# A change to a kernel

A Trainium2 kernel in raw Bass. Each change is traced through the code before it is run; then its result is given, and at the end why.

## The inputs

From the reference program:

~~~python
kernel_name = 'mk_adj_preln_d4_adj_r2_a666d0'
~~~

The reference program's inputs, by name, type and shape:

~~~text
x: float32 [4096, 128]
adj: float32 [4096, 4096]
L0_gnn_kernel: float32 [128, 128]
L0_gnn_bias: float32 [128]
L1_gnn_W1: float32 [128, 128]
L1_gnn_b1: float32 [128]
L1_gnn_W2: float32 [128, 128]
L1_gnn_b2: float32 [128]
L2_gnn_weight: float32 [3, 128, 128]
L2_gnn_bias: float32 [128]
L3_gnn_weight: float32 [128, 128]
~~~

## The kernel

This version passes the check below.

~~~python
from contextlib import ExitStack
import numpy as np
import concourse.bass as bass
from concourse import mybir
F32 = mybir.dt.float32
F32R = mybir.dt.float32r
ACT = mybir.ActivationFunctionType
ALU = mybir.AluOpType
N = 4096
P = 128
BANK = 512
SEG = 1024
SEGS = N // SEG
TILES = N // P
SUB = SEG // P
PRODUCTS = 6
EPS = 1e-5
WEIGHTS = 7
BIASES = 4
RESIDENT = [15, 31]
RAW = 5
SPLIT = 4
STREAMED = [j for j in range(TILES) if j not in RESIDENT]
LOADS = len(STREAMED) // RAW
assert len(STREAMED) % RAW == 0 and TILES % SPLIT == 0
SUMMED = {0: (4, 22, 24, 26, 29), 1: (20, 21, 23, 27, 30), 2: (1, 6, 10, 15, 19),
          4: (8, 13, 16, 18, 25, 28, 31), 5: (0, 2, 3, 5, 7, 9, 11, 12, 14, 17)}
SUMMED_BY_PE = (2, 5, 7, 11)
assert sorted(sum(SUMMED.values(), ())) == list(range(TILES))
START = -1
NORMED = (START, 0, 2, 4)
PLAIN = (1, 3)
NORM = [("center", 7), ("square", 11), ("variance", 14), ("weight", 14), ("deviation", 19),
        ("inverse_deviation", 20), ("scale", 20), ("split_high", 22), ("split_low", 23)]
WEIGHT_ONLY = [("evacuate", 4), ("weight", 7), ("split_high", 11), ("split_low", 12)]
STEPS = {
    0: [("evacuate", 4), ("residual", 5)] + NORM,
    1: WEIGHT_ONLY,
    2: [("evacuate", 4), ("residual", 5)] + NORM
       + [("diagonal", 21), ("broadcast", 24), ("normed", 29)],
    3: WEIGHT_ONLY,
    4: [("residual", 5)] + NORM,
    5: [("divide", 3)],
}
START_STEPS = [("center", 0), ("square", 1), ("variance", 3), ("weight", 3), ("deviation", 4),
               ("inverse_deviation", 5), ("scale", 5), ("split_high", 6), ("split_low", 7)]
OWN_STEPS = {
    2: [("degree", 26), ("keep_degree", 31)],
    5: [("merge", 16), ("degree", 20), ("inverse_degree", 25), ("spread_degree", 27),
        ("copy_degree", 31)],
}
def steps_after(p, q, j):
    first = isinstance(q, int)
    if p == 0 and first:
        quarter = j // SUB + 1
        steps = [(s, START, quarter) for s, at in START_STEPS if at == j % SUB and quarter < SEGS]
    else:
        kind, done = (p - 1, SEGS - 1) if first else (p, q - 1)
        steps = [(s, kind, done) for s, at in STEPS[kind] if at == j]
    return steps + [(s, p, q) for s, at in OWN_STEPS.get(p, []) if at == j]
def added_by_dve(p, first):
    return [j for j in SUMMED.get(p, ()) if first or p < PRODUCTS - 1 or j not in SUMMED_BY_PE]
def epilogues_before(kinds, kind):
    return SEGS * sum(k in kinds for k in range(START, kind))
def build(nc, adj_tiles, x_t, weights, biases, out_t):
    ctx = ExitStack()
    with ctx:
        def sbuf(name, shape, dtype=F32):
            return ctx.enter_context(nc.sbuf_tensor(name, shape, dtype))
        def psum(name, shape):
            return ctx.enter_context(nc.psum_tensor(name, shape, F32))
        def semaphore(name):
            return ctx.enter_context(nc.semaphore(name))
        g_high = [sbuf(f"g_high{i}", [P, N], F32R) for i in range(2)]
        g_low = [sbuf(f"g_low{i}", [P, N], F32R) for i in range(2)]
        x = sbuf("x", [P, N])
        h2 = sbuf("h2", [P, N])
        sums = sbuf("sums", [P, SEG])
        kept = sbuf("kept", [P, len(RESIDENT), N])
        raw = sbuf("raw", [P, RAW, SEG])
        a_high = sbuf("a_high", [P, SPLIT, SEG], F32R)
        a_low = sbuf("a_low", [P, SPLIT, SEG], F32R)
        scratch = sbuf("scratch", [P, SEG])
        squares = sbuf("squares", [P, SEG])
        h = sbuf("h", [P, SEG])
        w = sbuf("w", [P, WEIGHTS, P])
        w_next = sbuf("w_next", [P, 2, P])
        b = sbuf("b", [P, BIASES])
        identity = sbuf("identity", [P, P])
        identity_r = sbuf("identity_r", [P, P], F32R)
        centering = sbuf("centering", [P, P])
        ones = sbuf("ones", [P, P])
        average = sbuf("average", [P, 1])
        eps = sbuf("eps", [P, 1])
        std = sbuf("std", [P, SUB])
        rstd = sbuf("rstd", [P, SUB])
        degrees = sbuf("degrees", [P, SEGS * SUB])
        inverse = sbuf("inverse", [P, SUB])
        acc = psum("acc", [P, 2, SEG])
        centered = psum("centered", [P, SEG])
        g_psum = psum("g_psum", [P, SEG])
        raw_loaded = [semaphore(f"raw_loaded{i}") for i in range(RAW)]
        kept_loaded = [semaphore(f"kept_loaded{i}") for i in range(len(RESIDENT))]
        x_loaded = [semaphore(f"x_loaded{i}") for i in range(SEGS)]
        small_loaded = semaphore("small_loaded")
        zeroed = semaphore("zeroed")
        identity_made = semaphore("identity_made")
        constants_made = semaphore("constants_made")
        high_ready = semaphore("high_ready")
        low_ready = semaphore("low_ready")
        tile_added = semaphore("tile_added")
        tile_used = semaphore("tile_used")
        evacuated = semaphore("evacuated")
        x_ready = semaphore("x_ready")
        center_done = semaphore("center_done")
        square_ready = semaphore("square_ready")
        relu_ready = semaphore("relu_ready")
        variance_done = semaphore("variance_done")
        std_ready = semaphore("std_ready")
        rstd_ready = semaphore("rstd_ready")
        weight_done = semaphore("weight_done")
        scaled = semaphore("scaled")
        g_high_ready = semaphore("g_high_ready")
        g_ready = semaphore("g_ready")
        diagonal_ready = semaphore("diagonal_ready")
        broadcast_done = semaphore("broadcast_done")
        h2_ready = semaphore("h2_ready")
        h2_used = semaphore("h2_used")
        merged = semaphore("merged")
        degree_done = semaphore("degree_done")
        degree_kept = semaphore("degree_kept")
        degree_summed = semaphore("degree_summed")
        inverse_ready = semaphore("inverse_ready")
        inverse_diagonal = semaphore("inverse_diagonal")
        spread_done = semaphore("spread_done")
        spread_ready = semaphore("spread_ready")
        divided = semaphore("divided")
        out_ready = semaphore("out_ready")
        out_stored = semaphore("out_stored")
        W0, W1, W2, K0, K1, K2, W3 = (w[:, i, :] for i in range(7))
        TWICE_K2, K0_LESS_K2 = w_next[:, 0, :], w_next[:, 1, :]
        WEIGHT = {START: W0, 0: W1, 1: W2, 2: TWICE_K2, 3: identity[:], 4: W3}
        def columns(tensor, q, first=0, size=SEG):
            return tensor[:, bass.ds(q * SEG + first, size)]
        def each_sub(ap):
            return ap.rearrange("p (s f) -> p s f", s=SUB)
        def spread(column):
            return column.unsqueeze(2).broadcast_to([P, SUB, P])
        def tile_count(p, q, j):
            return (p * SEGS + q) * TILES + j + 1
        def added_count(p, q, j):
            if j < 0 and isinstance(q, int):
                p, q, j = p - 1, SEGS - 1, j + TILES
                first = False
            elif j < 0:
                later = sum(i > j + TILES for i in added_by_dve(p, False))
                assert later == sum(i > j + TILES for i in added_by_dve(p, True))
                return added_count(p, q, 0) - (0 in added_by_dve(p, False)) - later
            else:
                first = isinstance(q, int)
            before = sum(len(added_by_dve(i, True)) + (SEGS - 1) * len(added_by_dve(i, False))
                         for i in range(p))
            if not first:
                before += len(added_by_dve(p, True)) + (q - 1) * len(added_by_dve(p, False))
            return before + sum(i <= j for i in added_by_dve(p, first))
        def run_segments(engine, segment):
            for p in range(PRODUCTS):
                segment(p, 0)
                with engine.Fori(1, SEGS) as q:
                    segment(p, q)
        block = ctx.enter_context(nc.Block())
        @block.sync
        def _(sp):
            def segment(p, q):
                first = isinstance(q, int)
                for j in range(TILES):
                    source = adj_tiles[bass.ds(q * TILES + j, 1), :, :].rearrange("t p c -> (t p) c")
                    if j in RESIDENT:
                        if p == 0:
                            r = RESIDENT.index(j)
                            sp.dma_start(columns(kept[:, r, :], q), source).then_inc(kept_loaded[r], 16)
                        continue
                    k = STREAMED.index(j)
                    if p or not first or k >= RAW:
                        before = STREAMED[k - RAW] - (TILES if k < RAW else 0)
                        owner = p - 1 if k < RAW and first else p
                        owner_first = k >= RAW if first else False
                        if before % TILES in added_by_dve(owner, owner_first):
                            sp.wait_ge(tile_added, added_count(p, q, before))
                        else:
                            sp.wait_ge(low_ready, tile_count(p, q, before))
                    sp.dma_start(raw[:, k % RAW, :], source).then_inc(raw_loaded[k % RAW], 16)
            sp.dma_start(columns(x, 0), columns(x_t, 0)).then_inc(x_loaded[0], 16)
            run_segments(sp, segment)
        @block.gpsimd
        def _(pool):
            nc.gpsimd.memset(identity[:], 0.0).then_inc(zeroed, 1)
            pool.wait_ge(zeroed, 1)
            nc.gpsimd.affine_select(out=identity[:], in_=identity[:], compare_op=ALU.not_equal,
                                    fill=1.0, base=0, pattern=[[-1, P]],
                                    channel_multiplier=1).then_inc(identity_made, 1)
            with pool.Fori(0, SEGS) as q:
                pool.wait_ge(out_ready, q + 1)
                pool.dma_start(columns(out_t, q), columns(x, q)).then_inc(out_stored, 16)
                pool.wait_ge(out_stored, (q + 1) * 16)
        def tile_of(p, q, j):
            if j in RESIDENT:
                return kept[:, RESIDENT.index(j), bass.ds(q * SEG, SEG)]
            return raw[:, STREAMED.index(j) % RAW, :]
        @block.scalar
        def _(act):
            act.dma_start(w[:], weights).then_inc(small_loaded, 16)
            act.dma_start(b[:], biases).then_inc(small_loaded, 16)
            for q in range(1, SEGS):
                act.dma_start(columns(x, q), columns(x_t, q)).then_inc(x_loaded[q], 16)
            act.wait_ge(constants_made, 1)
            def evacuate(kind, q):
                act.wait_ge(tile_used, tile_count(kind, q, TILES - 1))
                y = acc[:, q % 2, :]
                if kind == 3:
                    step = nc.scalar.activation(h[:], y, ACT.Copy)
                else:
                    bias = b[:, kind:kind + 1]
                    step = nc.scalar.activation(h[:] if kind == 1 else scratch[:], y, ACT.Relu, bias=bias)
                step.then_inc(evacuated, 1)
            def square(kind, q):
                e = epilogues_before(NORMED, kind) + q
                act.wait_ge(center_done, e + 1)
                nc.scalar.activation(squares[:], centered[:], ACT.Square).then_inc(square_ready, 1)
                nc.scalar.activation(h[:], centered[:], ACT.Relu).then_inc(relu_ready, 1)
            def deviation(kind, q):
                e = epilogues_before(NORMED, kind) + q
                act.wait_ge(variance_done, e + 1)
                nc.scalar.activation(std[:], centered[:, 0:SUB], ACT.Sqrt,
                                     bias=eps[:]).then_inc(std_ready, 1)
            def split_high(kind, q):
                if kind in NORMED:
                    act.wait_ge(scaled, epilogues_before(NORMED, kind) + q + 1)
                    source = scratch
                else:
                    act.wait_ge(weight_done, (kind + 1) * SEGS + q + 1)
                    source = g_psum
                nc.scalar.activation(columns(g_high[(kind + 1) % 2], q), source[:],
                                     ACT.Copy).then_inc(g_high_ready, 1)
            def copy_degree(kind, q):
                act.wait_ge(spread_done, q + 1)
                nc.scalar.activation(squares[:], centered[:], ACT.Copy).then_inc(spread_ready, 1)
            steps = dict(evacuate=evacuate, square=square, deviation=deviation,
                         split_high=split_high, copy_degree=copy_degree)
            def segment(p, q):
                for j in range(TILES):
                    if j not in RESIDENT:
                        k = STREAMED.index(j)
                        act.wait_ge(raw_loaded[k % RAW], 16 * ((p * SEGS + q) * LOADS + k // RAW + 1))
                    elif p == 0:
                        act.wait_ge(kept_loaded[RESIDENT.index(j)], 16 * (q + 1))
                    if p or not isinstance(q, int) or j >= SPLIT:
                        act.wait_ge(tile_used, tile_count(p, q, j) - SPLIT)
                    nc.scalar.activation(a_high[:, j % SPLIT, :], tile_of(p, q, j),
                                         ACT.Copy).then_inc(high_ready, 1)
                    for step, kind, done in steps_after(p, q, j):
                        if step in steps:
                            steps[step](kind, done)
            for step, _ in START_STEPS:
                if step in steps:
                    steps[step](START, 0)
            run_segments(act, segment)
        @block.vector
        def _(dve):
            dve.wait_ge(identity_made, 1)
            dve.wait_ge(small_loaded, 32)
            nc.vector.memset(ones[:], 1.0)
            nc.vector.memset(average[:], 1.0 / P)
            nc.vector.memset(eps[:], EPS)
            nc.vector.tensor_copy(identity_r[:], identity[:])
            nc.vector.tensor_scalar(centering[:], identity[:], 1.0 / P, None, ALU.subtract)
            nc.vector.tensor_scalar(TWICE_K2, K2, 2.0, None, ALU.mult)
            nc.vector.tensor_tensor(K0_LESS_K2, K0, K2, ALU.subtract).then_inc(constants_made, 1)
            def residual(kind, q):
                if kind == 4:
                    dve.wait_ge(tile_used, tile_count(kind, q, TILES - 1))
                    step = nc.vector.scalar_tensor_tensor(columns(x, q), acc[:, q % 2, :], b[:, 3:4],
                                                          columns(x, q), ALU.add, ALU.add)
                else:
                    dve.wait_ge(evacuated, kind * SEGS + q + 1)
                    step = nc.vector.tensor_tensor(columns(x, q), columns(x, q), scratch[:], ALU.add)
                step.then_inc(x_ready, 1)
            def inverse_deviation(kind, q):
                e = epilogues_before(NORMED, kind) + q
                dve.wait_ge(std_ready, e + 1)
                nc.vector.reciprocal(rstd[:], std[:]).then_inc(rstd_ready, 1)
                dve.wait_ge(rstd_ready, e + 1)
            def scale(kind, q):
                dve.wait_ge(weight_done, (kind + 1) * SEGS + q + 1)
                nc.vector.tensor_tensor(each_sub(scratch[:]), each_sub(g_psum[:]), spread(rstd[:]),
                                        ALU.mult).then_inc(scaled, 1)
            def split_low(kind, q):
                dve.wait_ge(g_high_ready, (kind + 1) * SEGS + q + 1)
                source = scratch if kind in NORMED else g_psum
                nc.vector.tensor_tensor(columns(g_low[(kind + 1) % 2], q), source[:],
                                        columns(g_high[(kind + 1) % 2], q).bitcast(F32),
                                        ALU.subtract).then_inc(g_ready, 1)
            def diagonal(kind, q):
                nc.vector.tensor_tensor(each_sub(squares[:]),
                                        identity[:].unsqueeze(1).broadcast_to([P, SUB, P]),
                                        spread(rstd[:]), ALU.mult).then_inc(diagonal_ready, 1)
            def normed(kind, q):
                dve.wait_ge(broadcast_done, q + 1)
                nc.vector.tensor_tensor(columns(h2, q), h[:], centered[:], ALU.mult).then_inc(h2_ready, 1)
            def merge(p, q):
                if not isinstance(q, int):
                    dve.wait_ge(tile_used, tile_count(p, q, SUMMED_BY_PE[-1]))
                    dve.wait_ge(tile_added, added_count(p, q, dict(OWN_STEPS[5])["merge"]))
                    nc.vector.tensor_tensor(columns(h2, q), columns(h2, q), centered[:],
                                            ALU.add).then_inc(merged, 1)
            def keep_degree(p, q):
                dve.wait_ge(degree_done, q + 1)
                nc.vector.tensor_copy(degrees[:, bass.ds(q * SUB, SUB)],
                                      g_psum[:, 0:SUB]).then_inc(degree_kept, 1)
            def inverse_degree(p, q):
                dve.wait_ge(degree_done, SEGS + q + 1)
                nc.vector.tensor_tensor(inverse[:], degrees[:, bass.ds(q * SUB, SUB)],
                                        centered[:, 0:SUB], ALU.add).then_inc(degree_summed, 1)
                dve.wait_ge(degree_summed, q + 1)
                nc.vector.reciprocal(inverse[:], inverse[:]).then_inc(inverse_ready, 1)
                dve.wait_ge(inverse_ready, q + 1)
                nc.vector.tensor_tensor(each_sub(scratch[:]),
                                        identity[:].unsqueeze(1).broadcast_to([P, SUB, P]),
                                        spread(inverse[:]), ALU.mult).then_inc(inverse_diagonal, 1)
            def divide(p, q):
                dve.wait_ge(tile_used, tile_count(p, q, TILES - 1))
                dve.wait_ge(spread_ready, q + 1)
                nc.vector.tensor_tensor(scratch[:], acc[:, q % 2, :], squares[:],
                                        ALU.mult).then_inc(divided, 1)
                dve.wait_ge(divided, q + 1)
                nc.vector.tensor_tensor(columns(x, q), columns(x, q), scratch[:],
                                        ALU.add).then_inc(out_ready, 1)
            def add_tile(p, q, j):
                first = isinstance(q, int)
                mine = added_by_dve(p, first)
                if p in (0, 4) and j == mine[0]:
                    if p == 4:
                        dve.wait_ge(h2_used, q + 1)
                    step = nc.vector.tensor_copy(columns(h2, q), tile_of(p, q, j))
                else:
                    dve.wait_ge(tile_added, added_count(p, q, j) - 1)
                    if p == 5 and j == mine[-1] and not first:
                        dve.wait_ge(merged, q)
                    out = sums[:] if p in (2, 5) and j == mine[-1] else columns(h2, q)
                    step = nc.vector.tensor_tensor(out, columns(h2, q), tile_of(p, q, j), ALU.add)
                step.then_inc(tile_added, 1)
            steps = dict(residual=residual, inverse_deviation=inverse_deviation, scale=scale,
                         split_low=split_low, diagonal=diagonal, normed=normed, merge=merge,
                         keep_degree=keep_degree, inverse_degree=inverse_degree, divide=divide)
            def segment(p, q):
                for j in range(TILES):
                    dve.wait_ge(high_ready, tile_count(p, q, j))
                    nc.vector.tensor_tensor(a_low[:, j % SPLIT, :], tile_of(p, q, j),
                                            a_high[:, j % SPLIT, :].bitcast(F32),
                                            ALU.subtract).then_inc(low_ready, 1)
                    if j in added_by_dve(p, isinstance(q, int)):
                        add_tile(p, q, j)
                    for step, kind, done in steps_after(p, q, j):
                        if step in steps:
                            steps[step](kind, done)
            for step, _ in START_STEPS:
                if step in steps:
                    steps[step](START, 0)
            run_segments(dve, segment)
            divide(PRODUCTS - 1, SEGS - 1)
        @block.tensor
        def _(pe):
            pe.wait_ge(constants_made, 1)
            def halves(out, lhsT, rhs, start=True, stop=True):
                for s in range(0, SEG, BANK):
                    last = nc.tensor.matmul(out[:, s:s + BANK], lhsT, rhs(s), start=start, stop=stop)
                return last
            def center(kind, q):
                e = epilogues_before(NORMED, kind) + q
                if kind > START or q:
                    pe.wait_ge(std_ready, e)
                if kind == START:
                    pe.wait_ge(x_loaded[q], 16)
                else:
                    pe.wait_ge(x_ready, epilogues_before((0, 2, 4), kind) + q + 1)
                halves(centered, centering[:], lambda s: columns(x, q, s, BANK)).then_inc(center_done, 1)
            def variance(kind, q):
                e = epilogues_before(NORMED, kind) + q
                pe.wait_ge(square_ready, e + 1)
                pe.wait_ge(relu_ready, e + 1)
                for s in range(SUB):
                    last = nc.tensor.matmul(centered[:, s:s + 1], squares[:, s * P:s * P + P], average[:],
                                            start=True, stop=True)
                last.then_inc(variance_done, 1)
            def weight(kind, q):
                if kind in PLAIN:
                    pe.wait_ge(evacuated, kind * SEGS + q + 1)
                for s in range(SUB):
                    last = nc.tensor.matmul(g_psum[:, s * P:s * P + P], h[:, s * P:s * P + P],
                                            WEIGHT[kind], start=True, stop=True)
                last.then_inc(weight_done, 1)
            def broadcast(kind, q):
                pe.wait_ge(diagonal_ready, q + 1)
                halves(centered, ones[:], lambda s: squares[:, s:s + BANK]).then_inc(broadcast_done, 1)
            def degree(p, q):
                pe.wait_ge(tile_added, added_count(p, q, added_by_dve(p, False)[-1]))
                if p == 5 and isinstance(q, int):
                    pe.wait_ge(std_ready, SEGS * len(NORMED))
                out = g_psum if p == 2 else centered
                for s in range(SUB):
                    last = nc.tensor.matmul(out[:, s:s + 1], sums[:, s * P:s * P + P], ones[:, 0:1],
                                            start=True, stop=True)
                last.then_inc(degree_done, 1)
            def spread_degree(p, q):
                pe.wait_ge(inverse_diagonal, q + 1)
                halves(centered, ones[:], lambda s: scratch[:, s:s + BANK]).then_inc(spread_done, 1)
            steps = dict(center=center, variance=variance, weight=weight, broadcast=broadcast,
                         degree=degree, spread_degree=spread_degree)
            def segment(p, q):
                first = isinstance(q, int)
                y = acc[:, q % 2, :]
                for j in range(TILES):
                    if first and j % SUB == 0:
                        pe.wait_ge(g_ready, p * SEGS + j // SUB + 1)
                    high = g_high[p % 2][:, j * P:j * P + P]
                    low = g_low[p % 2][:, j * P:j * P + P]
                    pe.wait_ge(low_ready, tile_count(p, q, j))
                    for part, a, g in ((0, a_high, high), (1, a_low, high), (2, a_high, low)):
                        for s in range(0, SEG, BANK):
                            step = nc.tensor.matmul(
                                y[:, s:s + BANK], g, a[:, j % SPLIT, s:s + BANK],
                                start=j == 0 and part == 0, stop=j == TILES - 1 and part == 2)
                    if p == PRODUCTS - 1 and not first and j in SUMMED_BY_PE:
                        if j == SUMMED_BY_PE[0]:
                            pe.wait_ge(spread_ready, q)
                        for a in (a_high, a_low):
                            for s in range(0, SEG, BANK):
                                step = nc.tensor.matmul(
                                    centered[:, s:s + BANK], identity_r[:], a[:, j % SPLIT, s:s + BANK],
                                    start=j == SUMMED_BY_PE[0] and a is a_high,
                                    stop=j == SUMMED_BY_PE[-1] and a is a_low)
                    step.then_inc(tile_used, 1)
                    if p in (3, 4) and j == 1:
                        pe.wait_ge(h2_ready, q + 1)
                        step = halves(y, K1 if p == 3 else K0_LESS_K2,
                                      lambda s: columns(h2, q, s, BANK), start=False, stop=False)
                        if p == 4:
                            step.then_inc(h2_used, 1)
                    for step, kind, done in steps_after(p, q, j):
                        if step in steps:
                            steps[step](kind, done)
            for step, _ in START_STEPS:
                if step in steps:
                    steps[step](START, 0)
            run_segments(pe, segment)
def kernel(x, adj, L0_gnn_kernel, L0_gnn_bias, L1_gnn_W1, L1_gnn_b1, L1_gnn_W2, L1_gnn_b2,
           L2_gnn_weight, L2_gnn_bias, L3_gnn_weight):
    import concourse.bacc as bacc
    from concourse.bass_utils import run_bass_kernel_spmd
    nc = bacc.Bacc("TRN2", target_bir_lowering=False, num_devices=1)
    arrays = {}
    def give(name, array):
        arrays[name] = np.ascontiguousarray(array)
        return nc.dram_tensor(name, arrays[name].shape, F32, kind="ExternalInput").ap()
    tiles = np.asarray(adj).reshape(SEGS, SEG, TILES, P).transpose(0, 2, 3, 1)
    adj_tiles = give("adj_tiles", tiles.reshape(SEGS * TILES, P, SEG))
    x_t = give("x_t", np.asarray(x).T)
    chebyshev = np.asarray(L2_gnn_weight)
    matrices = [L0_gnn_kernel, L1_gnn_W1, L1_gnn_W2, chebyshev[0], chebyshev[1], chebyshev[2], L3_gnn_weight]
    weights = give("weights", np.stack([np.asarray(m) for m in matrices], axis=1))
    vectors = [L0_gnn_bias, L1_gnn_b1, L1_gnn_b2, L2_gnn_bias]
    biases = give("biases", np.stack([np.asarray(v) for v in vectors], axis=1))
    out_t = nc.dram_tensor("out_t", (P, N), F32, kind="ExternalOutput").ap()
    build(nc, adj_tiles, x_t, weights, biases, out_t)
    result = run_bass_kernel_spmd(nc, [arrays], core_ids=[0])
    return np.ascontiguousarray(result.results[0]["out_t"].T)
~~~

## The check

Each version is built for the chip and then run in the instruction-level simulator with its race detector on. The run must end, and the outputs must be finite and agree with the reference within bounds. A version can fail by a data race, a semaphore race, a deadlock, NaN or inf, wrong values, a read of memory that it has not written, or a refusal by the build. The simulator fills memory that was never written with NaN and refuses most reads of bytes that still belong to an earlier tile. The race detector takes semaphore waits and drains, with what follows from them, as order. Queue order serves between TensorE's matmuls and transposes, except in the row-tile case below; on another engine it does not order a compute instruction's write after an earlier compute instruction's read, whatever the distance. It also counts as data races, when nothing orders them, two engines on one PSUM bank and 32-partition quadrant, reads included; two matmuls from different row tiles of one tiling mode into one bank and quadrant; and two Pool instructions in which different Q7 cores both read or both write the same 16 partitions, the cores being counted from each operand's start partition. A wait on an engine's compute instruction covers its earlier compute instructions. Most reads of SBUF or PSUM bytes last written under another tensor's name are refused, padding included.

## Change 1, to the kernel above

~~~diff
--- before.py
+++ after.py
@@ -23,30 +23,32 @@
 STREAMED = [j for j in range(TILES) if j not in RESIDENT]
 LOADS = len(STREAMED) // RAW
 assert len(STREAMED) % RAW == 0 and TILES % SPLIT == 0
-SUMMED = {0: (4, 22, 24, 26, 29), 1: (20, 21, 23, 27, 30), 2: (1, 6, 10, 15, 19),
-          4: (8, 13, 16, 18, 25, 28, 31), 5: (0, 2, 3, 5, 7, 9, 11, 12, 14, 17)}
-SUMMED_BY_PE = (2, 5, 7, 11)
+SUMMED = {0: (1, 17, 20, 23, 26, 29), 1: (4, 21, 22, 27, 30), 2: (3, 9, 13, 24),
+          4: (7, 11, 15, 19, 25, 28, 31), 5: (0, 2, 5, 6, 8, 10, 12, 14, 16, 18)}
+SUMMED_BY_PE = (2, 6, 10, 14)
 assert sorted(sum(SUMMED.values(), ())) == list(range(TILES))
 START = -1
 NORMED = (START, 0, 2, 4)
 PLAIN = (1, 3)
-NORM = [("center", 7), ("square", 11), ("variance", 14), ("weight", 14), ("deviation", 19),
-        ("inverse_deviation", 20), ("scale", 20), ("split_high", 22), ("split_low", 23)]
+NORM = [("center", 7), ("square", 10), ("variance", 12), ("weight", 12), ("deviation", 17),
+        ("inverse_deviation", 17), ("scale", 19), ("scale_rest", 20), ("split_high", 21),
+        ("split_low", 22)]
 WEIGHT_ONLY = [("evacuate", 4), ("weight", 7), ("split_high", 11), ("split_low", 12)]
 STEPS = {
     0: [("evacuate", 4), ("residual", 5)] + NORM,
     1: WEIGHT_ONLY,
     2: [("evacuate", 4), ("residual", 5)] + NORM
-       + [("diagonal", 21), ("broadcast", 24), ("normed", 29)],
+       + [("diagonal", 18), ("broadcast", 23), ("normed", 28)],
     3: WEIGHT_ONLY,
     4: [("residual", 5)] + NORM,
     5: [("divide", 3)],
 }
-START_STEPS = [("center", 0), ("square", 1), ("variance", 3), ("weight", 3), ("deviation", 4),
-               ("inverse_deviation", 5), ("scale", 5), ("split_high", 6), ("split_low", 7)]
+START_STEPS = [("center", 0), ("square", 1), ("variance", 2), ("weight", 2), ("deviation", 3),
+               ("inverse_deviation", 4), ("scale", 5), ("scale_rest", 5), ("split_high", 6),
+               ("split_low", 7)]
 OWN_STEPS = {
     2: [("degree", 26), ("keep_degree", 31)],
-    5: [("merge", 16), ("degree", 20), ("inverse_degree", 25), ("spread_degree", 27),
+    5: [("merge", 20), ("degree", 22), ("inverse_degree", 27), ("spread_degree", 29),
         ("copy_degree", 31)],
 }
 def steps_after(p, q, j):
@@ -233,9 +235,17 @@
                 act.wait_ge(variance_done, e + 1)
                 nc.scalar.activation(std[:], centered[:, 0:SUB], ACT.Sqrt,
                                      bias=eps[:]).then_inc(std_ready, 1)
+            def scale(kind, q, subs=range(SUB // 2)):
+                act.wait_ge(weight_done, (kind + 1) * SEGS + q + 1)
+                act.wait_ge(rstd_ready, epilogues_before(NORMED, kind) + q + 1)
+                for s in subs:
+                    nc.scalar.activation(each_sub(scratch[:])[:, s, :], each_sub(g_psum[:])[:, s, :],
+                                         ACT.Copy, scale=rstd[:, s:s + 1]).then_inc(scaled, 1)
+            def scale_rest(kind, q):
+                scale(kind, q, range(SUB // 2, SUB))
             def split_high(kind, q):
                 if kind in NORMED:
-                    act.wait_ge(scaled, epilogues_before(NORMED, kind) + q + 1)
+                    act.wait_ge(scaled, SUB * (epilogues_before(NORMED, kind) + q + 1))
                     source = scratch
                 else:
                     act.wait_ge(weight_done, (kind + 1) * SEGS + q + 1)
@@ -245,8 +255,8 @@
             def copy_degree(kind, q):
                 act.wait_ge(spread_done, q + 1)
                 nc.scalar.activation(squares[:], centered[:], ACT.Copy).then_inc(spread_ready, 1)
-            steps = dict(evacuate=evacuate, square=square, deviation=deviation,
-                         split_high=split_high, copy_degree=copy_degree)
+            steps = dict(evacuate=evacuate, square=square, deviation=deviation, scale=scale,
+                         scale_rest=scale_rest,                         split_high=split_high, copy_degree=copy_degree)
             def segment(p, q):
                 for j in range(TILES):
                     if j not in RESIDENT:
@@ -290,10 +300,6 @@
                 dve.wait_ge(std_ready, e + 1)
                 nc.vector.reciprocal(rstd[:], std[:]).then_inc(rstd_ready, 1)
                 dve.wait_ge(rstd_ready, e + 1)
-            def scale(kind, q):
-                dve.wait_ge(weight_done, (kind + 1) * SEGS + q + 1)
-                nc.vector.tensor_tensor(each_sub(scratch[:]), each_sub(g_psum[:]), spread(rstd[:]),
-                                        ALU.mult).then_inc(scaled, 1)
             def split_low(kind, q):
                 dve.wait_ge(g_high_ready, (kind + 1) * SEGS + q + 1)
                 source = scratch if kind in NORMED else g_psum
@@ -349,8 +355,7 @@
                     out = sums[:] if p in (2, 5) and j == mine[-1] else columns(h2, q)
                     step = nc.vector.tensor_tensor(out, columns(h2, q), tile_of(p, q, j), ALU.add)
                 step.then_inc(tile_added, 1)
-            steps = dict(residual=residual, inverse_deviation=inverse_deviation, scale=scale,
-                         split_low=split_low, diagonal=diagonal, normed=normed, merge=merge,
+            steps = dict(residual=residual, inverse_deviation=inverse_deviation, split_low=split_low, diagonal=diagonal, normed=normed, merge=merge,
                          keep_degree=keep_degree, inverse_degree=inverse_degree, divide=divide)
             def segment(p, q):
                 for j in range(TILES):
~~~

### Trace

1. The diff, hunk by hunk.
- SUMMED and SUMMED_BY_PE: which product adds each tile into `h2` or `sums`, and which tiles PE adds into `centered` in product 5. They touch `tile_added` counts and SP waits.
- NORM, STEPS[2], START_STEPS: earlier steps and a new `scale_rest`. They touch `centered`, `g_psum`, `squares`, `scratch`, `rstd`.
- OWN_STEPS[5]: merge 16→20, degree 20→22, inverse_degree 25→27, spread_degree 27→29.
- Scalar block: `scale`/`scale_rest` make eight [128,128] Copy activations from `g_psum` into `scratch`, with `rstd[:, s:s+1]` as scale; `scaled` now counts by 8.
- Vector block: `scale` is removed, with its `weight_done` wait; both dicts are edited.

2. The partition of tiles. Product 0 has 1,17,20,23,26,29; product 1 has 4,21,22,27,30; product 2 has 3,9,13,24; product 4 has 7,11,15,19,25,28,31; product 5 has 0,2,5,6,8,10,12,14,16,18. That is 6+5+4+7+10 = 32 with no repeat, so the sorted assert holds.

3. SP reuse counts. STREAMED skips 15 and 31, so its last five are 26 to 30. For a wrapped `before` in a looped segment (q not an int), the count is taken through `later`. In product 0, before = 26-32 gives later = 1 (29) in both forms. In product 4, tile 28 gives later = 1 (31). Product 5 has none of 26..30. The assert `later == ...` holds, since the PE tiles 2, 6, 10, 14 lie below all of these.

4. The new scalar operands. A Copy activation reading PSUM in fp32 and writing SBUF is legal for ScalarE. The Trainium skill gives scale as an immediate or a [128,1] per-partition pointer, and `rstd[:, s:s+1]` is [128,1]. Column s of `rstd` is the variance column s, which came from sub-block s, and `each_sub(scratch[:])[:, s, :]` is the same sub-block. The values match the old product.

5. Does ScalarE read `rstd` and `g_psum` after they are written? `rstd_ready` >= e+1 is incremented by the reciprocal only, once per epilogue, and `weight_done` >= (kind+1)*4+q+1 covers the matmuls. For START, q=0: rstd_ready >= 1, weight_done >= 1. For kind 4, q=3: e=15, so 16, and 24. Both counts are reached.

6. Is `scratch` overwritten while VectorE still reads it? The earlier readers are the previous `split_low` and this epilogue's `residual`. Both precede the reciprocal on VectorE, and the wait on `rstd_ready` covers them. `split_high` waits for `scaled` >= 8(e+1), and the first trip supplies exactly 8 (4 at j=5 in `scale`, 4 in `scale_rest`). At e=15 it is 128.

7. Is `rstd` overwritten under ScalarE's reads? The next reciprocal waits `std_ready` >= e+2, whose increment comes from a later ScalarE instruction. `std` itself is rewritten by ScalarE only after its `rstd_ready` wait in the previous `scale`. Both directions are ordered.

8. `g_psum` reuse. The next normed `weight` comes behind `variance` on PE, which waits `square_ready` from a later ScalarE instruction. In product 2, `degree` at 26 writes `g_psum` and waits for the add at tile 24; VectorE passed `split_low` at 22, which waited `g_high_ready`, an increment after both scale steps. Tile 24 lies after 22, so those reads are covered. `keep_degree` at 31 waits `degree_done`, and this also protects `sums`.

9. `diagonal` now runs at 18, without the lost `weight_done` wait. It writes `squares`, which `variance` reads. VectorE at 17 waited `std_ready` >= e+1, and ScalarE produced that after `variance_done` >= e+1. The matmul reads have ended. `broadcast` at 23 writes `centered` after `diagonal_ready`, hence after `deviation` read it.

10. Cross-engine progress in the normal epilogue. ScalarE issues the deviation after tile 17, VectorE the reciprocal after its tile 17, and ScalarE waits for it at 19. VectorE needs `high_ready` for 17 and then `std_ready` there, both from ScalarE. PE issues weight at 12. Split_high is 21, split_low 22. No loop arises here. In START, deviation 3, reciprocal 4, scale 5 and split_low 7 feed the PE wait at tile 8, also consistent.

11. Product 5, q=0. `added_by_dve(5, True)` is all ten tiles, the last being 18. The add at 18 goes to `sums`; `not first` is false, so there is no `merged` wait. `merge` does nothing for an int q. Degree at 22 waits for that add and for `std_ready` >= 16, reached at deviation 17. The segment completes.

12. Product 5, q=1, inside the Fori. `added_by_dve(5, False)` removes 2,6,10,14 and leaves 0,5,8,12,16,18, so `mine[-1]` is 18. At j=18, `add_tile` executes `if p == 5 and j == mine[-1] and not first: dve.wait_ge(merged, q)`, that is merged >= 1. Who increments `merged`? Only `merge`, with `.then_inc(merged, 1)`, on VectorE's own queue, and only for non-int q. Its step is now `("merge", 20)`, after j=20. So before this wait the value of `merged` is 0.

13. Does anything else raise it? No: `merged` appears in no other engine's block. VectorE's stream stands at the wait at j=18, so the merge two tiles later is never reached. The old table had merge at 16 and the last add at 17, which put the increment first. Moving merge past 18 reverses this.

14. The surroundings stop as well. VectorE never issues the split of tile 19, so PE stops at `low_ready` for 19, ScalarE at `tile_used` for 23, SP at a reuse wait and Pool at `out_ready` >= 2. The stop does not depend on timing.

15. Other new orderings in product 5. `centered` is complete at PE tile 14, before merge at 20; `spread_ready` >= q at tile 2 comes from ScalarE's 31 of the previous segment. `scratch` written by `inverse_degree` at 27 in q=0 follows `split_low` at 22, which waited for ScalarE's read. No fault is added there.

16. Weighing. The handover of scale to ScalarE holds through `rstd_ready`, `weight_done` and the multiplied `scaled` count. The self-wait on `merged` in product 5, second segment, is certain on every schedule, and no race was found before it. The run is forecast to hang.

Verdict before the run: it deadlocks (chance of passing: 2 in 100).

### Result

The version deadlocked.

~~~text
DeadlockException: Deadlock detected!
simulate(): machine quiescent with 18 timeline(s) still parked — deadlock:
  Core 0: DVE waits for an instruction of its own.
  The program has branches, so an instruction said to be still to come may never run.
  Core 0: DVE is stuck at I-6075 (TensorTensor, kernel.py:356): merged (Sem135) is 0 and must be >= 1. DVE I-6088 (TensorTensor, kernel.py:320) would add 1, but comes 6 instructions after this wait, on the same engine.
  Core 0: PL is stuck at I-10047 (FusedRegOps, just before kernel.py:206): out_ready (Sem144) is 1 and must be >= 2. DVE I-5986 (TensorTensor, kernel.py:342) adds 1 on each 
~~~

## Trying a fix

Steps 12 and 13 found it: the message's DVE at I-6075 waits for `merged` (Sem135) >= 1 at 0, and I-6088, six instructions later on DVE, is the merge. The repair must issue merge after tile 16's add and before tile 18's; 17 is the latest such slot.

~~~diff
--- before.py
+++ after.py
@@ -49,5 +49,5 @@
 OWN_STEPS = {
     2: [("degree", 26), ("keep_degree", 31)],
-    5: [("merge", 20), ("degree", 22), ("inverse_degree", 27), ("spread_degree", 29),
+    5: [("merge", 17), ("degree", 22), ("inverse_degree", 27), ("spread_degree", 29),
         ("copy_degree", 31)],
 }
~~~

At 17 the merge waits for PE's tile 14 and for the add of tile 16, both reachable, since PE needs splits already issued and ScalarE's `spread_ready` of the previous segment. It then raises `merged` to q before the add of 18 asks for it, and `sums` gains the PE part. Degree at 22 waits for that add, so `centered` is read first. What remains is a fault in later segments that the hang hid; none shows in the counts. Chance of passing: 91 in 100.

The patched version passed the check.

The run confirms that the hang is gone and no fault shows behind it; on a chip the patched version was not run. The patch cures the fault and gives up merge's slot at 20. "The repair must issue merge" before tile 18's add is too strong: swapping 18 in product 5 with 21 in product 1 would put the last add after 20 (untested), still before degree at 22.

## Why change 1 failed

An engine's later instruction cannot meet its own earlier wait; the code and the message give this rule. Before the change, merge at 16 and the last add at 17 protected these lines. The Trainium skill's debugging page lists unsatisfiable semaphore waits as a cause of kernel hangs, and its PSUM page calls VectorE's queue strict FIFO. A chip would therefore hang too (not run).

The trace in hindsight. The forecast of a hang was right, and steps 12 and 13 decided it.

Step 14 is false in "ScalarE at `tile_used` for 23". SP must reload the raw slot of tile 18 for tile 23 (STREAMED indices 17 and 22) and waits on `tile_added` for 18's add, which is never issued. ScalarE waits on `raw_loaded` before `tile_used`, so it stops there.

Step 6 is false in "4 at j=5 in `scale`" for the first trip: START with q = 0 runs in the loop over `START_STEPS`, before any j. The total of 8 stands.

The patched version keeps ScalarE's `scale`, so the doubts closed in steps 4 to 10 are settled for the simulator only.

To carry over. When a change to a schedule moves an increment of a semaphore or a wait on it, as this one moved both, compare the new position of each increment with every wait on that semaphore in the same engine's stream, and count what other engines add to it, including the order of steps within one tile and the first segment that skips the increment.
